# A change to a kernel

A Trainium2 kernel in raw Bass. Each change is traced through the code before it is run; then its result is given, and at the end why.

## The inputs

From the reference program:

~~~python
kernel_name = 'mk_conv_preact_d1_conv_nchw384_r2_6287c4'
_drawn_inputs = setup_inputs
def setup_inputs(seed: int=0):
    np.random.seed(seed)
    _w = jnp.asarray
    def _rec_inputs():
        import jax
        import jax.numpy as jnp
        _gk = jax.random.key(seed)
        x = -0.0001538 + 1 * jax.random.normal(jax.random.fold_in(_gk, 1), (16, 192, 32, 32), jnp.float32)
        return x
    x = _rec_inputs()
    def _L0_conv_setup():
        import jax, jax.numpy as jnp
        import numpy as np
        DIM = 192
        DIM_HEAD = 32
        NUM_HEAD = DIM // DIM_HEAD
        SCALE = DIM_HEAD ** (-0.5)
        key = jax.random.key(seed)
        k1, k2, k3, k4 = jax.random.split(key, 4)
        x = jax.random.normal(k1, (16, DIM, 32, 32), dtype=jnp.float32)
        qkv_w = jax.random.normal(k2, (3 * DIM, DIM), dtype=jnp.float32) * DIM ** (-0.5)
        proj_w = jax.random.normal(k3, (DIM, DIM), dtype=jnp.float32) * DIM ** (-0.5)
        proj_b = jax.random.normal(k4, (DIM,), dtype=jnp.float32) * 0.01
        return {'x': x, 'qkv_w': qkv_w, 'proj_w': proj_w, 'proj_b': proj_b}
    _L0_conv_all = _L0_conv_setup()
    _L0_conv_in = {k: v for k, v in _L0_conv_all.items() if k in ('qkv_w', 'proj_w', 'proj_b')}
    del _L0_conv_all
    return {'x': x, 'L0_conv_qkv_w': _L0_conv_in['qkv_w'], 'L0_conv_proj_w': _L0_conv_in['proj_w'], 'L0_conv_proj_b': _L0_conv_in['proj_b']}
def setup_inputs(seed=0):
    import zlib
    import numpy as np
    out = dict(_drawn_inputs(seed))
    spreads = {}
    factors = {'L0_conv_proj_b': 6.007}
    for name, (base, spread) in spreads.items():
        noise = np.random.default_rng([zlib.crc32(name.encode()), seed]).standard_normal(out[name].shape)
        drawn = base * np.exp(spread * noise) if base else spread * noise
        out[name] = jnp.asarray(drawn.astype(out[name].dtype))
    for name, factor in factors.items():
        out[name] = (out[name] * factor).astype(out[name].dtype)
    return out
~~~

## The kernel

This version passes the check below.

~~~python
from contextlib import ExitStack
from math import sqrt
import numpy as np
import concourse.bass as bass
from concourse import mybir
F32 = mybir.dt.float32
F16 = mybir.dt.float16
ALU = mybir.AluOpType
ACT = mybir.ActivationFunctionType
AX_X = mybir.AxisListType.X
BATCH = 16
C = 192
H = W = 32
N = H * W
HEADS = 6
D = C // HEADS
GROUPS = 32
GROUP = C // GROUPS
EPS = 1e-5
SCALE = D ** -0.5
P = 128
HALF = 512
HALVES = N // HALF
TILES = N // P
PAIRS = HEADS // 2
SLOTS = PAIRS * TILES
CB = C - P
SCORE_UNITS = 4
SCORE_BANKS = 2
MAX_BANKS = 3
MAX_UNITS = SCORE_UNITS * SLOTS // MAX_BANKS
RING = 4
PAIR_RING = 4
OM = C // 2
STACK = 3 * D
SHIFTED = STACK + 2
SHIFT = 2.0 ** 15
LIMIT = 8192.0
XHAT_MAX = sqrt(GROUP * N)
PROJ_LIMIT = 64.0
SHIFT_SLOTS = {1: 2, 9: 0, 17: 1}
MEAN_SLOT, VAR_SLOT = 3, 4
XHAT_SLOTS = (5, 6, 7, 8)
XLO_SLOT = 9
V_SLOTS = (0, 2, 8, 10)
QK_SLOTS = (12, 15, 16, 19, 20, 21)
PROJ_SLOTS = (13, 14, 18, 22)
STACK_SLOTS = {20: 0, 22: 1}
LAST_STACK_SLOT = 3
LOAD_SLOT = 9
HEADS_TAKEN = TILES
SUMS_TAKEN = TILES + 5
SUMS_SPREAD = TILES + 6
INVERTED = TILES + 7
INV_SPREAD = TILES + 8
DIVIDED = TILES + 9
MOVED = (23, 20, 20)
QUAD = 4
QUAD_ADDED = QUAD + 2
QUAD_COUNTED = QUAD + 5
STATS = 9
XHAT = 8
LO = 2
MOVE = 16
ATTN_MOVES = 4
STACK_MOVES = 6
class Step:
    def __init__(self, b, at, extras):
        self.b = b
        self.parity = at % 2
        self.attend = 0 <= at < BATCH
        self.maxima = 0 <= at + 1 < BATCH
        self.project_in = 0 <= at + 2 < BATCH
        self.tail = 0 <= at - 1 < BATCH
        self.extras = extras
    def extra(self, s):
        if s in SHIFT_SLOTS and (self.attend if SHIFT_SLOTS[s] == PAIRS - 1 else self.maxima):
            return "shift", SHIFT_SLOTS[s]
        if self.project_in and s in (MEAN_SLOT, VAR_SLOT):
            return ("mean", 0) if s == MEAN_SLOT else ("var", 0)
        if self.maxima and s in V_SLOTS:
            return "v", V_SLOTS.index(s)
        if self.project_in and s in QK_SLOTS:
            return "qk", QK_SLOTS.index(s)
        if self.tail and s in PROJ_SLOTS:
            return "proj", PROJ_SLOTS.index(s)
        return None
    def ordinal(self, slot):
        return self.extras + sum(self.extra(s) is not None for s in range(slot))
    def due(self, s, offset, every):
        at = s - offset
        if at % every == 0 and at >= 0 and self.attend:
            return [(self.b, self.parity, at // every)]
        if at % every == 0 and -SLOTS <= at < 0 and self.tail:
            return [(self.b - 1, 1 - self.parity, (at + SLOTS) // every)]
        return []
    def moved(self, s):
        return [x for p in range(PAIRS) for x in self.due(s, MOVED[p], TILES) if x[2] == p]
SPREAD = 4 * HALF // P
SETUP = 19
LOOP_FIRST, LOOP_END = 1, 13
def run_steps(eng, step):
    extras = 0
    for at in range(-2, LOOP_FIRST):
        st = Step(at, at, extras)
        step(st)
        extras = st.ordinal(SLOTS)
    per = Step(LOOP_FIRST, LOOP_FIRST, 0).ordinal(SLOTS)
    with eng.Fori(0, (LOOP_END - LOOP_FIRST) // 2) as i:
        for k in range(2):
            step(Step(2 * i + (LOOP_FIRST + k), LOOP_FIRST + k, 2 * per * i + (extras + per * k)))
    extras += per * (LOOP_END - LOOP_FIRST)
    for at in range(LOOP_END, BATCH + 1):
        st = Step(at, at, extras)
        step(st)
        extras = st.ordinal(SLOTS)
def due(count):
    return not isinstance(count, int) or count > 0
def group_norm_attention(nc, x, qkv_wT, proj_wT, proj_b, group_mean, identity, out):
    with ExitStack() as ctx:
        def sb(name, shape, dt):
            return ctx.enter_context(nc.sbuf_tensor(name, shape, dt))
        def psum(name, shape):
            return ctx.enter_context(nc.psum_tensor(name, shape, F32))
        def sem(name):
            return ctx.enter_context(nc.semaphore(name))
        scores_ps = psum("scores_ps", [P, SCORE_BANKS, HALF])
        max_ps = psum("max_ps", [P, MAX_BANKS, HALF])
        extra_ps = psum("extra_ps", [P, HALF])
        heads_ps = psum("heads_ps", [P, HALF])
        sums_ps = psum("sums_ps", [P, HALF])
        q_stack = sb("q_stack", [P, 2, HEADS, N], F16)
        k_stack = sb("k_stack", [P, 2, HEADS, N], F16)
        v_sb = sb("v_sb", [P, 2, TILES, C], F32)
        probs = sb("probs", [P, 2, RING, N], F32)
        prob_pairs = sb("prob_pairs", [P, 2, PAIR_RING, N], F32)
        xhat_a_hi = sb("xhat_a_hi", [P, 2, N], F16)
        xhat_a_lo = sb("xhat_a_lo", [P, 2, N], F16)
        xhat_b = sb("xhat_b", [P, 2, N], F16)
        xhat = sb("xhat", [P, 2, N], F32)
        x_sb = sb("x_sb", [P, 2, N], F32)
        qk_hi = sb("qk_hi", [P, 3, N], F16)
        qk_lo = sb("qk_lo", [P, 3, N], F16)
        heads_sb = sb("heads_sb", [P, 2, HALF], F32)
        sums_sb = sb("sums_sb", [P, HALF], F32)
        sums_spread = sb("sums_spread", [P, SPREAD], F32)
        inv_spread = sb("inv_spread", [P, SPREAD], F32)
        inv_rows = nc.dram_tensor("inv_rows", (4, HALF), F32, kind="Internal").ap()
        inv_sb = sb("inv_sb", [P, HALF], F32)
        heads_out = sb("heads_out", [P, HALF], F32)
        heads_hi = sb("heads_hi", [P, HALF], F16)
        heads_lo = sb("heads_lo", [P, HALF], F16)
        attn_a_hi = sb("attn_a_hi", [P, N], F16)
        attn_a_lo = sb("attn_a_lo", [P, N], F16)
        attn_b = sb("attn_b", [P, N], F16)
        x_res = sb("x_res", [OM, 2, N], F32)
        projected = sb("projected", [OM, 2, HALF], F32)
        w_f32 = prob_pairs[:, 0, 0:2, 0:3 * C]
        wp_f32 = prob_pairs[:, 0, 2:4, 0:C]
        w_abs = prob_pairs[:, 1, 0:2, 0:3 * C]
        wp_abs = prob_pairs[:, 1, 2:4, 0:C]
        w_hi = sb("w_hi", [P, 2, 3 * C], F16)
        w_lo = sb("w_lo", [P, 2, 3 * C], F16)
        wp_hi = sb("wp_hi", [P, 2, C], F16)
        wp_lo = sb("wp_lo", [P, 2, C], F16)
        bias = sb("bias", [OM, 2], F32)
        mean_a = sb("mean_a", [P, 2, P], F32)
        mean_b = sb("mean_b", [CB, 2, P], F32)
        ident = sb("ident", [P, P], F32)
        ones = sb("ones", [P, P], F32)
        l1_max = sb("l1_max", [P, 4], F32)
        unscale = sb("unscale", [P, 4], F32)
        rescale = sb("rescale", [P, 4], F32)
        proj_unscale = sb("proj_unscale", [P, 1], F32)
        exp_scale = sb("exp_scale", [P, 1], F32)
        half_stats = sb("half_stats", [P, 2, HALVES, 6], F32)
        chan_stats = sb("chan_stats", [P, 2, 2], F32)
        neg_mu = sb("neg_mu", [P, 2], F32)
        mu_off = sb("mu_off", [P, 2], F32)
        mu_off2 = sb("mu_off2", [P, 2], F32)
        chan_var = sb("chan_var", [P, 2], F32)
        var_eps = sb("var_eps", [P, 2], F32)
        minus_half = sb("minus_half", [P, 2], F32)
        rstd = sb("rstd", [P, 2], F32)
        neg_mu_rstd = sb("neg_mu_rstd", [P, 2], F32)
        half_max = sb("half_max", [P, 2, TILES, HALVES], F32)
        neg_max = sb("neg_max", [P, 2 * TILES], F32)
        shift_rows = sb("shift_rows", [2 * TILES, 2, P], F16)
        const_loaded = sem("const_loaded")
        setup = sem("setup")
        l1_ready = sem("l1_ready")
        x_loaded = sem("x_loaded")
        stats_step = sem("stats_step")
        halves_seen = sem("halves_seen")
        rstd_step = sem("rstd_step")
        xhat_ready = sem("xhat_ready")
        xlo_ready = sem("xlo_ready")
        max_filled = [sem(f"max_filled{i}") for i in range(MAX_BANKS)]
        max_read = [sem(f"max_read{i}") for i in range(MAX_BANKS)]
        extra_filled = sem("extra_filled")
        extra_freed = sem("extra_freed")
        qk_hi_ready = sem("qk_hi_ready")
        stacked = [sem(f"stacked{p}") for p in range(PAIRS)]
        neg_max_ready = sem("neg_max_ready")
        shift_step = sem("shift_step")
        shift_moved = sem("shift_moved")
        scores_ready = sem("scores_ready")
        probs_ready = sem("probs_ready")
        pairs_added = sem("pairs_added")
        heads_done = sem("heads_done")
        sums_done = sem("sums_done")
        quads_added = sem("quads_added")
        heads_taken = sem("heads_taken")
        sums_taken = sem("sums_taken")
        sums_spread_out = sem("sums_spread_out")
        inverted = sem("inverted")
        inv_gathered = sem("inv_gathered")
        inv_broadcast = sem("inv_broadcast")
        divided = sem("divided")
        heads_hi_ready = sem("heads_hi_ready")
        heads_lo_ready = sem("heads_lo_ready")
        proj_taken = sem("proj_taken")
        residual_added = sem("residual_added")
        attn_moved = sem("attn_moved")
        res_loaded = sem("res_loaded")
        y_stored = sem("y_stored")
        block = ctx.enter_context(nc.Block())
        @block.sync
        def _(sp):
            sp.dma_start(w_f32[:, 0, :], qkv_wT[0:P, :]).then_inc(const_loaded, MOVE)
            for r in range(2):
                sp.dma_start(w_f32[CB * r:CB * (r + 1), 1, :], qkv_wT[P:C, :]).then_inc(const_loaded, MOVE)
            sp.dma_start(wp_f32[:, 0, :], proj_wT[0:P, :]).then_inc(const_loaded, MOVE)
            for r in range(2):
                sp.dma_start(wp_f32[CB * r:CB * (r + 1), 1, :], proj_wT[P:C, :]).then_inc(const_loaded, MOVE)
            sp.dma_start(bias[:, :], proj_b).then_inc(const_loaded, MOVE)
            sp.dma_start(ident[:, :], identity).then_inc(const_loaded, MOVE)
            sp.dma_start(mean_a[:, 0, :], group_mean[0:P, 0:P]).then_inc(const_loaded, MOVE)
            sp.dma_start(mean_b[:, 0, :], group_mean[P:C, 0:P]).then_inc(const_loaded, MOVE)
            for r in range(2):
                to = slice(CB * r, CB * (r + 1))
                sp.dma_start(mean_a[:, 1, to], group_mean[0:P, P:C]).then_inc(const_loaded, MOVE)
                sp.dma_start(mean_b[:, 1, to], group_mean[P:C, P:C]).then_inc(const_loaded, MOVE)
            def load_x(j):
                sp.dma_start(x_sb[:, 0, :], x[j, 0:P, :]).then_inc(x_loaded, MOVE)
                for r in range(2):
                    sp.dma_start(x_sb[CB * r:CB * (r + 1), 1, :], x[j, P:C, :]).then_inc(x_loaded, MOVE)
            load_x(0)
            sp.sem_inc(y_stored, MOVE)
            def stack_pair(par, p):
                for stack, row, parts in ((q_stack, 2 * D * p, (qk_hi, qk_lo, qk_hi)),
                                          (k_stack, C + 2 * D * p, (qk_hi, qk_hi, qk_lo))):
                    for n, part in enumerate(parts):
                        sp.dma_start(stack[D * n:D * (n + 1), par, 2 * p:2 * p + 2, :],
                                     part[row % P:row % P + 2 * D, row // P, :]).then_inc(stacked[p], MOVE)
            def step(st):
                b = st.b
                for s in range(SLOTS):
                    if s == LAST_STACK_SLOT and st.maxima:
                        if st.tail:
                            sp.wait_ge(scores_ready, SCORE_UNITS * SLOTS * b)
                        stack_pair(1 - st.parity, PAIRS - 1)
                    if s > 0 and st.extra(s - 1) is not None and st.extra(s - 1)[0] == "shift":
                        p = st.extra(s - 1)[1]
                        j, par = (b, st.parity) if p == PAIRS - 1 else (b + 1, 1 - st.parity)
                        sp.wait_ge(shift_step, 2 * (PAIRS * j + p + 1))
                        for part in range(2):
                            sp.dma_start(q_stack[STACK + part:STACK + part + 1, par, 2 * p:2 * p + 2, :],
                                         shift_rows[:, part, :]).then_inc(shift_moved, MOVE)
                    for j, par, p in st.due(s, SUMS_SPREAD, TILES):
                        k = PAIRS * j + p
                        sp.wait_ge(sums_taken, k + 1)
                        sp.dma_start(sums_spread[:, :], sums_sb[0:P:D, :]
                                     ).then_inc(sums_spread_out, MOVE)
                    for j, par, p in st.due(s, INV_SPREAD, TILES):
                        k = PAIRS * j + p
                        sp.wait_ge(inverted, k + 1)
                        sp.dma_start(inv_rows[:, :].rearrange("g (q n) -> (g q) n", n=SPREAD),
                                     inv_spread[:, :]).then_inc(inv_gathered, MOVE)
                        sp.wait_ge(inv_gathered, MOVE * (k + 1))
                        sp.dma_start(inv_sb[:, :], inv_rows[:, :].unsqueeze(1).broadcast_to([4, D, HALF])
                                     ).then_inc(inv_broadcast, MOVE)
                    for j, par, p in st.moved(s):
                        if p == 0 and st.tail:
                            sp.wait_ge(residual_added, 4 * b)
                        else:
                            sp.wait_ge(heads_lo_ready, PAIRS * j + p + 1)
                        for half in range(HALVES):
                            n, rows = slice(HALF * half, HALF * (half + 1)), slice(2 * D * half, 2 * D * (half + 1))
                            for lo, (to, row) in enumerate((((attn_a_hi, 0), (attn_a_lo, 0)),
                                                            ((attn_a_hi, 2 * D), (attn_a_lo, 2 * D)),
                                                            ((attn_b, 0), (attn_b, 2 * D)))[p]):
                                sp.dma_start(to[row:row + 2 * D, n],
                                             (heads_hi, heads_lo)[lo][rows, :]).then_inc(attn_moved, MOVE)
                    if s == 4 and st.tail:
                        sp.wait_ge(y_stored, MOVE * b)
                        sp.dma_start(x_res[:, :, :],
                                     x[b - 1, :, :].rearrange("(t p) n -> p t n", p=OM)).then_inc(res_loaded, MOVE)
                    if s == LOAD_SLOT and st.project_in and not (isinstance(b, int) and b + 3 >= BATCH):
                        sp.wait_ge(xhat_ready, XHAT * (b + 3))
                        load_x(b + 3)
                    if s == SLOTS - 1 and st.tail:
                        sp.wait_ge(residual_added, 4 * b)
                        sp.dma_start(out[b - 1, :, :].rearrange("(t p) n -> p t n", p=OM),
                                     x_res[:, :, :]).then_inc(y_stored, MOVE)
                    if s in STACK_SLOTS and st.project_in:
                        p = STACK_SLOTS[s]
                        sp.wait_ge(extra_freed, st.ordinal(QK_SLOTS[3 if p == 0 else 5]) + 1)
                        if st.attend:
                            sp.wait_ge(scores_ready, SCORE_UNITS * (SLOTS * b + TILES * (p + 1)))
                        stack_pair(st.parity, p)
            run_steps(sp, step)
            sp.wait_ge(y_stored, MOVE * (BATCH + 1))
        @block.tensor
        def _(pe):
            pe.wait_ge(setup, 5)
            for i in range(4):
                ps = extra_ps[:, 0:C] if i == 3 else (scores_ps[:, i, 0:C] if i < 2 else max_ps[:, 0, 0:C])
                w = (wp_abs[:, :, :] if i == 3 else w_abs[:, :, C * i:C * (i + 1)])
                pe.matmul(ps, ones[:, :], w[:, 0, :], start=True, stop=False)
                last = pe.matmul(ps, ones[0:CB, :], w[0:CB, 1, :], start=False, stop=True)
            last.then_inc(l1_ready, 1)
            def row_max(st, s, u):
                p, tile = divmod(s, TILES)
                a, half = divmod(u, 2)
                par, h = 1 - st.parity, 2 * p + a
                turn, bank = divmod(SCORE_UNITS * s + u, MAX_BANKS)
                g = MAX_UNITS * (st.b + 1) + turn
                if tile == 0 and u == 0:
                    pe.wait_ge(stacked[p], MOVE * STACK_MOVES * (st.b + 2))
                if due(g):
                    pe.wait_ge(max_read[bank], g)
                pe.matmul(max_ps[:, bank, :], q_stack[0:STACK, par, h, P * tile:P * (tile + 1)],
                          k_stack[0:STACK, par, h, HALF * half:HALF * (half + 1)],
                          start=True, stop=True).then_inc(max_filled[bank], 1)
            def fill(st, s, part):
                kind, i = st.extra(s)
                g = st.ordinal(s)
                if part == 0 and due(g):
                    pe.wait_ge(extra_freed, g)
                last = None
                if kind == "shift" and part == 0:
                    j = st.b if i == PAIRS - 1 else st.b + 1
                    pe.wait_ge(neg_max_ready, PAIRS * j + i + 1)
                    last = pe.transpose(extra_ps[0:2 * TILES, 0:P], neg_max[:, :], ident[:, :])
                elif kind in ("mean", "var") and part == 0:
                    pe.wait_ge(stats_step, STATS * (st.b + 2) + (6 if kind == "mean" else 9))
                    for t in range(2):
                        per_chan = (chan_stats[:, 0, 0:1], chan_stats[0:CB, 1, 0:1]) if kind == "mean" else \
                            (chan_var[:, 0:1], chan_var[0:CB, 1:2])
                        pe.matmul(extra_ps[:, t:t + 1], mean_a[:, t, :], per_chan[0], start=True, stop=False)
                        last = pe.matmul(extra_ps[:, t:t + 1], mean_b[:, t, :], per_chan[1],
                                         start=False, stop=True)
                elif kind == "qk":
                    t, half = divmod(i, 2)
                    if i == 0 and part == 0:
                        pe.wait_ge(xlo_ready, LO * (st.b + 3))
                    o, n, par = slice(P * t, P * (t + 1)), slice(HALF * half, HALF * (half + 1)), st.parity
                    last = product(part, extra_ps[:, :], w_hi[:, :, o], w_lo[:, :, o], xhat_a_hi[:, par, n],
                                   xhat_a_lo[:, par, n], xhat_b[:, par, n])
                elif kind == "v":
                    par, o = 1 - st.parity, slice(2 * C, 3 * C)
                    n = slice(P * (2 * i + part), P * (2 * i + part + 1))
                    to = extra_ps[:, C * part:C * (part + 1)]
                    pe.matmul(to, xhat_a_hi[:, par, n], w_hi[:, 0, o], start=True, stop=False)
                    pe.matmul(to, xhat_a_hi[:, par, n], w_lo[:, 0, o], start=False, stop=False)
                    pe.matmul(to, xhat_a_lo[:, par, n], w_hi[:, 0, o], start=False, stop=False)
                    pe.matmul(to, xhat_b[:, par, n], w_hi[:, 1, o], start=False, stop=False)
                    second = pe.matmul(to, xhat_b[0:CB, par, n], w_lo[0:CB, 1, o], start=False, stop=True)
                    last = second if part == 1 else None
                elif kind == "proj":
                    t, half = divmod(i, 2)
                    if i == 0 and part == 0:
                        pe.wait_ge(attn_moved, MOVE * ATTN_MOVES * PAIRS * st.b)
                    o, n = slice(OM * t, OM * (t + 1)), slice(HALF * half, HALF * (half + 1))
                    last = product(part, extra_ps[0:OM, :], wp_hi[:, :, o], wp_lo[:, :, o], attn_a_hi[:, n],
                                   attn_a_lo[:, n], attn_b[:, n])
                if last is not None:
                    last.then_inc(extra_filled, 1)
            def product(part, to, hi, lo, a_hi, a_lo, b):
                if part == 0:
                    pe.matmul(to, hi[:, 0, :], a_hi, start=True, stop=False)
                    pe.matmul(to, lo[:, 0, :], a_hi, start=False, stop=False)
                    pe.matmul(to, hi[:, 0, :], a_lo, start=False, stop=False)
                    return None
                pe.matmul(to, hi[:, 1, :], b, start=False, stop=False)
                return pe.matmul(to, lo[0:CB, 1, :], b[0:CB, :], start=False, stop=True)
            def score(st, s, u):
                p, tile = divmod(s, TILES)
                a, half = divmod(u, 2)
                h, g = 2 * p + a, SCORE_UNITS * (SLOTS * st.b + s) + u
                if tile == 0 and u == 0:
                    pe.wait_ge(shift_moved, MOVE * 2 * (PAIRS * st.b + p + 1))
                if due(g - SCORE_BANKS + 1):
                    pe.wait_ge(probs_ready, g - SCORE_BANKS + 1)
                pe.matmul(scores_ps[:, u_bank(s, u), :],
                          k_stack[0:SHIFTED, st.parity, h, P * tile:P * (tile + 1)],
                          q_stack[0:SHIFTED, st.parity, h, HALF * half:HALF * (half + 1)],
                          start=True, stop=True).then_inc(scores_ready, 1)
            def weigh(b, par, s):
                p, tile = divmod(s, TILES)
                pe.wait_ge(probs_ready, SCORE_UNITS * (SLOTS * b + s + 1))
                if tile == 0 and due(PAIRS * b + p):
                    pe.wait_ge(heads_taken, PAIRS * b + p)
                for half in range(HALVES):
                    for a in range(2):
                        at, h = D * (2 * half + a), 2 * p + a
                        last = pe.matmul(heads_ps[at:at + D, :],
                                         v_sb[:, par, tile, D * h:D * (h + 1)],
                                         probs[:, a, s % RING, HALF * half:HALF * (half + 1)],
                                         start=(tile == 0), stop=(tile == TILES - 1))
                last.then_inc(heads_done, 1)
            def count(b, q):
                p, first = divmod(q, 2)
                pe.wait_ge(quads_added, 4 * (SLOTS // QUAD * b + q + 1))
                if first == 0 and due(PAIRS * b + p):
                    pe.wait_ge(sums_taken, PAIRS * b + p)
                for half in range(HALVES):
                    for a in range(2):
                        at = D * (2 * half + a)
                        last = pe.matmul(sums_ps[at:at + D, :], ones[:, 0:D],
                                         prob_pairs[:, a, (2 * q + 1) % PAIR_RING, HALF * half:HALF * (half + 1)],
                                         start=(first == 0), stop=(first == 1))
                last.then_inc(sums_done, 1)
            pe.wait_ge(setup, SETUP)
            def step(st):
                for s in range(SLOTS):
                    for u in range(SCORE_UNITS):
                        if st.attend:
                            score(st, s, u)
                        if u == 0:
                            for j, par, q in st.due(s, QUAD_COUNTED, QUAD):
                                count(j, q)
                        if u == 1:
                            if s == 0 and st.tail:
                                weigh(st.b - 1, 1 - st.parity, SLOTS - 1)
                            elif s > 0 and st.attend:
                                weigh(st.b, st.parity, s - 1)
                        if u >= 2 and st.extra(s) is not None:
                            fill(st, s, u - 2)
                        if st.maxima:
                            row_max(st, s, u)
            run_steps(pe, step)
        @block.scalar
        def _(act):
            def take(st, s):
                kind, i = s > 0 and st.extra(s - 1) or (None, 0)
                if kind in ("qk", "v", "proj"):
                    g = st.ordinal(s - 1)
                    act.wait_ge(extra_filled, g + 1)
                if kind == "qk":
                    t, half = divmod(i, 2)
                    if i == 0 and due(st.b + 2):
                        for p in range(PAIRS):
                            act.wait_ge(stacked[p], MOVE * STACK_MOVES * (st.b + 2))
                    nc.scalar.copy(qk_hi[:, t, HALF * half:HALF * (half + 1)],
                                   extra_ps[:, :]).then_inc(qk_hi_ready, 1)
                elif kind == "v":
                    nc.scalar.copy(v_sb[:, 1 - st.parity, 2 * i:2 * i + 2, :].rearrange("p t c -> p (t c)"),
                                   extra_ps[:, 0:2 * C]).then_inc(extra_freed, 1)
                elif kind == "proj":
                    if i >= 2:
                        act.wait_ge(residual_added, 4 * (st.b - 1) + i - 1)
                    elif i == 0:
                        act.wait_ge(res_loaded, MOVE * st.b)
                    nc.scalar.activation(projected[:, i % 2, :], extra_ps[0:OM, :], ACT.Identity,
                                         bias=bias[:, i // 2:i // 2 + 1], scale=proj_unscale[0:OM, 0:1]
                                         ).then_inc(extra_freed, 1)
            def split_heads(st, s):
                for j, par, p in st.due(s, DIVIDED + 1, TILES):
                    k = PAIRS * j + p
                    act.wait_ge(divided, k + 1)
                    if due(k):
                        act.wait_ge(attn_moved, MOVE * ATTN_MOVES * k)
                    nc.scalar.copy(heads_hi[:, :], heads_out[:, :]).then_inc(heads_hi_ready, 1)
            def normalise(st, k):
                t, hi, half = k // 4, k // 2 % 2, k % 2
                if k == 0:
                    act.wait_ge(rstd_step, 2 * (st.b + 3))
                    if due(st.b + 2):
                        act.wait_ge(xlo_ready, LO * (st.b + 2))
                n = slice(HALF * half, HALF * (half + 1))
                to = (xhat[:, t, n], (xhat_a_hi, xhat_b)[t][:, st.parity, n])[hi]
                nc.scalar.activation(to, x_sb[:, t, n], ACT.Identity, bias=neg_mu_rstd[:, t:t + 1],
                                     scale=rstd[:, t:t + 1]).then_inc(xhat_ready, 1)
            def copies(st, s):
                for j, par, p in st.due(s, HEADS_TAKEN, TILES):
                    k = PAIRS * j + p
                    act.wait_ge(heads_done, TILES * (k + 1))
                    if due(k - 1):
                        act.wait_ge(divided, k - 1)
                    nc.scalar.copy(heads_sb[:, (par + p) % 2, :], heads_ps[:, :]).then_inc(heads_taken, 1)
                for j, par, p in st.due(s, SUMS_TAKEN, TILES):
                    k = PAIRS * j + p
                    act.wait_ge(sums_done, 2 * (k + 1))
                    if due(k):
                        act.wait_ge(sums_spread_out, MOVE * k)
                    nc.scalar.copy(sums_sb[:, :], sums_ps[:, :]).then_inc(sums_taken, 1)
            def between(st, s, u):
                if u == 1:
                    split_heads(st, s)
                if st.project_in and s in XHAT_SLOTS and u % 2 == 1:
                    normalise(st, 2 * XHAT_SLOTS.index(s) + u // 2)
                if u == 2:
                    copies(st, s)
            def step(st):
                for s in range(SLOTS):
                    take(st, s)
                    if st.attend:
                        for u in range(SCORE_UNITS):
                            a, half = divmod(u, 2)
                            g = SCORE_UNITS * (SLOTS * st.b + s) + u
                            if u == 0 and due(SLOTS * st.b + s - RING + 1):
                                act.wait_ge(heads_done, SLOTS * st.b + s - RING + 1)
                                act.wait_ge(pairs_added, 2 * (SLOTS // 2 * st.b + (s - RING) // 2 + 1))
                            act.wait_ge(scores_ready, g + 1)
                            nc.scalar.activation(probs[:, a, s % RING, HALF * half:HALF * (half + 1)],
                                                 scores_ps[:, u_bank(s, u), :], ACT.Exp,
                                                 scale=exp_scale[:, 0:1]).then_inc(probs_ready, 1)
                            between(st, s, u)
                    else:
                        for u in range(SCORE_UNITS):
                            between(st, s, u)
            run_steps(act, step)
        @block.gpsimd
        def _(pool):
            def step(st):
                for s in range(SLOTS):
                    if st.project_in and s == VAR_SLOT:
                        pool.wait_ge(extra_freed, st.ordinal(s) + 1)
                        nc.gpsimd.tensor_tensor(rstd[:, :], var_eps[:, :], minus_half[:, :],
                                                ALU.pow).then_inc(rstd_step, 1)
                        pool.wait_ge(rstd_step, 2 * (st.b + 2) + 1)
                        nc.gpsimd.tensor_tensor(neg_mu_rstd[:, :], neg_mu[:, :], rstd[:, :],
                                                ALU.mult).then_inc(rstd_step, 1)
                    if st.project_in and s == XLO_SLOT:
                        pool.wait_ge(xhat_ready, XHAT * (st.b + 3))
                        nc.gpsimd.tensor_tensor(xhat_a_lo[:, st.parity, :], xhat[:, 0, :],
                                                xhat_a_hi[:, st.parity, :], ALU.subtract).then_inc(xlo_ready, 1)
                        pool.wait_ge(xlo_ready, 2 * (st.b + 2) + 1)
                        nc.gpsimd.tensor_tensor(xhat_b[CB:P, st.parity, :], xhat[CB:P, 1, :],
                                                xhat_b[CB:P, st.parity, :], ALU.subtract).then_inc(xlo_ready, 1)
                        pool.wait_ge(xlo_ready, 2 * (st.b + 3))
                    for j, par, p in st.due(s, DIVIDED + 2, TILES):
                        k = PAIRS * j + p
                        pool.wait_ge(heads_hi_ready, k + 1)
                        nc.gpsimd.tensor_tensor(heads_lo[:, :], heads_out[:, :], heads_hi[:, :],
                                                ALU.subtract).then_inc(heads_lo_ready, 1)
                    if st.tail and s - 1 in PROJ_SLOTS:
                        i = PROJ_SLOTS.index(s - 1)
                        t, half = divmod(i, 2)
                        pool.wait_ge(extra_freed, st.ordinal(s - 1) + 1)
                        if i == 0:
                            pool.wait_ge(res_loaded, MOVE * st.b)
                        n = slice(HALF * half, HALF * (half + 1))
                        nc.gpsimd.tensor_tensor(x_res[:, t, n], projected[:, i % 2, :], x_res[:, t, n],
                                                ALU.add).then_inc(residual_added, 1)
                    if st.attend and s % 2 == 1:
                        j = s // 2
                        for a in range(2):
                            pool.wait_ge(probs_ready, SCORE_UNITS * (SLOTS * st.b + s) + 2 * (a + 1))
                            q = SLOTS // QUAD * st.b + (j - PAIR_RING) // 2
                            if a == 0 and j % 2 == 0 and due(q + 1):
                                pool.wait_ge(quads_added, 4 * (q + 1))
                            elif a == 0 and due(q + 1):
                                pool.wait_ge(sums_done, q + 1)
                            nc.gpsimd.tensor_tensor(prob_pairs[:, a, j % PAIR_RING, :],
                                                    probs[:, a, (s - 1) % RING, :],
                                                    probs[:, a, s % RING, :], ALU.add).then_inc(pairs_added, 1)
            run_steps(pool, step)
        @block.vector
        def _(dve):
            nc.vector.memset(minus_half[:, :], -0.5)
            nc.vector.memset(k_stack[STACK:SHIFTED, :, :, :], SHIFT)
            nc.vector.memset(ones[:, :], 1.0).then_inc(setup, 1)
            dve.wait_ge(const_loaded, MOVE * 14)
            for t in range(2):
                for w, absolute in ((w_f32, w_abs), (wp_f32, wp_abs)):
                    nc.vector.scalar_tensor_tensor(out=absolute[:, t, :], in0=w[:, t, :], scalar=-1.0,
                                                   in1=w[:, t, :], op0=ALU.mult,
                                                   op1=ALU.max).then_inc(setup, 1)
            dve.wait_ge(l1_ready, 1)
            nc.vector.tensor_reduce(l1_max[:, 0:2], scores_ps[:, :, 0:C], AX_X, ALU.max).then_inc(setup, 1)
            nc.vector.tensor_reduce(l1_max[:, 2:3], max_ps[:, 0, 0:C], AX_X, ALU.max).then_inc(setup, 1)
            nc.vector.tensor_reduce(l1_max[:, 3:4], extra_ps[:, 0:C], AX_X, ALU.max).then_inc(setup, 1)
            dve.wait_ge(setup, 8)
            nc.vector.tensor_scalar(unscale[:, 0:3], l1_max[:, 0:3], XHAT_MAX / LIMIT, 1e-30,
                                    ALU.mult, ALU.max).then_inc(setup, 1)
            nc.vector.tensor_scalar(unscale[:, 3:4], l1_max[:, 3:4], 1.0 / PROJ_LIMIT, 1e-30,
                                    ALU.mult, ALU.max).then_inc(setup, 1)
            dve.wait_ge(setup, 10)
            nc.vector.reciprocal(rescale[:, :], unscale[:, :]).then_inc(setup, 1)
            nc.vector.tensor_scalar(exp_scale[:, :], unscale[:, 0:1], unscale[:, 1:2], SCALE,
                                    ALU.mult, ALU.mult)
            nc.vector.tensor_scalar(proj_unscale[:, :], unscale[:, 2:3], unscale[:, 3:4], None, ALU.mult)
            dve.wait_ge(setup, 11)
            for i in range(3):
                sec = slice(C * i, C * (i + 1))
                nc.vector.tensor_scalar(w_f32[:, :, sec], w_f32[:, :, sec], rescale[:, i:i + 1], None,
                                        ALU.mult).then_inc(setup, 1)
            nc.vector.tensor_scalar(wp_f32[:, :, :], wp_f32[:, :, :], rescale[:, 3:4], None,
                                    ALU.mult).then_inc(setup, 1)
            dve.wait_ge(setup, 15)
            nc.vector.tensor_copy(w_hi[:, :, :], w_f32[:, :, :]).then_inc(setup, 1)
            nc.vector.tensor_copy(wp_hi[:, :, :], wp_f32[:, :, :]).then_inc(setup, 1)
            dve.wait_ge(setup, 17)
            nc.vector.tensor_tensor(w_lo[:, :, :], w_f32[:, :, :], w_hi[:, :, :], ALU.subtract).then_inc(setup, 1)
            nc.vector.tensor_tensor(wp_lo[:, :, :], wp_f32[:, :, :], wp_hi[:, :, :],
                                    ALU.subtract).then_inc(setup, 1)
            def half_statistics(st, n):
                t, half = divmod(n, 2)
                if n == 0:
                    dve.wait_ge(x_loaded, MOVE * 3 * (st.b + 3))
                nc.vector.bn_stats(half_stats[:, t, half, :],
                                   x_sb[:, t, HALF * half:HALF * (half + 1)]).then_inc(stats_step, 1)
            def statistics(st):
                dve.wait_ge(stats_step, STATS * (st.b + 2) + 4)
                dve.sem_inc(halves_seen, 1)
                for t in range(2):
                    nc.vector.bn_aggr(chan_stats[:, t, :],
                                      half_stats[:, t, :, :].rearrange("p a b -> p (a b)")).then_inc(stats_step, 1)
            def row_max(st, s, u):
                p, tile = divmod(s, TILES)
                a, half = divmod(u, 2)
                k = PAIRS * (st.b + 1) + p
                turn, bank = divmod(SCORE_UNITS * s + u, MAX_BANKS)
                dve.wait_ge(max_filled[bank], MAX_UNITS * (st.b + 1) + turn + 1)
                if tile == 0 and u == 0 and due(k):
                    dve.wait_ge(neg_max_ready, k)
                nc.vector.tensor_reduce(half_max[:, a, tile, half:half + 1], max_ps[:, bank, :], AX_X,
                                        ALU.max).then_inc(max_read[bank], 1)
            def read(st, s):
                kind, i = st.extra(s)
                g = st.ordinal(s)
                if kind == "shift":
                    k = PAIRS * (st.b if i == PAIRS - 1 else st.b + 1) + i
                    dve.wait_ge(extra_filled, g + 1)
                    if due(k):
                        dve.wait_ge(shift_moved, MOVE * 2 * k)
                    turned = extra_ps[0:2 * TILES, 0:P]
                    nc.vector.tensor_scalar(shift_rows[:, 0, :], turned, 1.0 / SHIFT, None,
                                            ALU.mult).then_inc(shift_step, 1)
                    dve.wait_ge(shift_step, 2 * k + 1)
                    nc.vector.scalar_tensor_tensor(out=shift_rows[:, 1, :], in0=turned, scalar=1.0 / SHIFT,
                                                   in1=shift_rows[:, 0, :], op0=ALU.mult,
                                                   op1=ALU.subtract).then_inc(shift_step, 1)
                    dve.wait_ge(shift_step, 2 * k + 2)
                    dve.sem_inc(extra_freed, 1)
                elif kind == "mean":
                    j = st.b + 2
                    dve.wait_ge(extra_filled, g + 1)
                    nc.vector.tensor_scalar(neg_mu[:, :], extra_ps[:, 0:2], -1.0, None,
                                            ALU.mult).then_inc(extra_freed, 1)
                    dve.wait_ge(extra_freed, g + 1)
                    nc.vector.tensor_tensor(mu_off[:, :], chan_stats[:, :, 0], neg_mu[:, :],
                                            ALU.add).then_inc(stats_step, 1)
                    dve.wait_ge(stats_step, STATS * j + 7)
                    nc.vector.tensor_tensor(mu_off2[:, :], mu_off[:, :], mu_off[:, :],
                                            ALU.mult).then_inc(stats_step, 1)
                    dve.wait_ge(stats_step, STATS * j + 8)
                    nc.vector.tensor_tensor(chan_var[:, :], chan_stats[:, :, 1], mu_off2[:, :],
                                            ALU.add).then_inc(stats_step, 1)
                elif kind == "var":
                    dve.wait_ge(extra_filled, g + 1)
                    nc.vector.tensor_scalar(var_eps[:, :], extra_ps[:, 0:2], EPS, None,
                                            ALU.add).then_inc(extra_freed, 1)
                elif kind == "qk":
                    t, half = divmod(i, 2)
                    n = slice(HALF * half, HALF * (half + 1))
                    dve.wait_ge(qk_hi_ready, 6 * (st.b + 2) + i + 1)
                    nc.vector.tensor_tensor(qk_lo[:, t, n], extra_ps[:, :], qk_hi[:, t, n],
                                            ALU.subtract).then_inc(extra_freed, 1)
            def add_quad(j, q, a, half):
                n = slice(HALF * half, HALF * (half + 1))
                dve.wait_ge(pairs_added, 4 * (SLOTS // QUAD * j + q) + 3 + a)
                second = prob_pairs[:, a, (2 * q + 1) % PAIR_RING, n]
                nc.vector.tensor_tensor(second, prob_pairs[:, a, 2 * q % PAIR_RING, n], second,
                                        ALU.add).then_inc(quads_added, 1)
            def step(st):
                for s in range(SLOTS):
                    for u in range(SCORE_UNITS):
                        for half in range(HALVES):
                            for j, par, q in st.due(s, QUAD_ADDED + half, QUAD):
                                if u % 2 == 1:
                                    add_quad(j, q, u // 2, half)
                        if u == 0 and s > 0 and st.extra(s - 1) is not None:
                            read(st, s - 1)
                        if st.project_in and s < 2 and u % 2 == 0:
                            half_statistics(st, 2 * s + u // 2)
                        if st.project_in and s == 1 and u == 3:
                            statistics(st)
                        if st.maxima:
                            row_max(st, s, u)
                    for j, par, p in st.due(s, INVERTED, TILES):
                        k = PAIRS * j + p
                        dve.wait_ge(sums_spread_out, MOVE * (k + 1))
                        if due(k):
                            dve.wait_ge(inv_gathered, MOVE * k)
                        nc.vector.reciprocal(inv_spread[:, :], sums_spread[:, :]).then_inc(inverted, 1)
                    for j, par, p in st.due(s, DIVIDED, TILES):
                        k = PAIRS * j + p
                        dve.wait_ge(inv_broadcast, MOVE * (k + 1))
                        if due(k):
                            dve.wait_ge(heads_lo_ready, k)
                        nc.vector.tensor_tensor(heads_out[:, :], heads_sb[:, (par + p) % 2, :], inv_sb[:, :],
                                                ALU.mult).then_inc(divided, 1)
                    if s % TILES == TILES - 1 and st.maxima:
                        for bank in range(MAX_BANKS):
                            dve.wait_ge(max_read[bank], MAX_UNITS * (st.b + 1)
                                        + (SCORE_UNITS * (s + 1) - bank + MAX_BANKS - 1) // MAX_BANKS)
                        nc.vector.tensor_reduce(neg_max[:, :],
                                                half_max[:, :, :, :].rearrange("p a t h -> p (a t) h"),
                                                AX_X, ALU.max, negate=True).then_inc(neg_max_ready, 1)
            run_steps(dve, step)
def u_bank(s, u):
    return (SCORE_UNITS * s + u) % SCORE_BANKS
def kernel(x, L0_conv_qkv_w, L0_conv_proj_w, L0_conv_proj_b):
    import concourse.bacc as bacc
    from concourse.bass_utils import run_bass_kernel_spmd
    channel = np.arange(C) // GROUP
    paired = np.arange(C).reshape(PAIRS, 2, D).transpose(0, 2, 1).reshape(C)
    order = np.concatenate([paired, C + paired, np.arange(2 * C, 3 * C)])
    arrays = {
        "x": np.ascontiguousarray(x).reshape(BATCH, C, N),
        "qkv_wT": np.ascontiguousarray(np.asarray(L0_conv_qkv_w).T[:, order]),
        "proj_wT": np.ascontiguousarray(np.asarray(L0_conv_proj_w).T),
        "proj_b": np.ascontiguousarray(np.asarray(L0_conv_proj_b).reshape(2, OM).T),
        "group_mean": np.where(channel[:, None] == channel[None, :], np.float32(1.0 / GROUP), np.float32(0.0)),
        "identity": np.eye(P, dtype=np.float32),
    }
    nc = bacc.Bacc("TRN2", target_bir_lowering=False, num_devices=1)
    ins = [nc.dram_tensor(name, a.shape, mybir.dt.from_np(a.dtype), kind="ExternalInput").ap()
           for name, a in arrays.items()]
    out = nc.dram_tensor("out", (BATCH, C, N), F32, kind="ExternalOutput").ap()
    group_norm_attention(nc, *ins, out)
    r = run_bass_kernel_spmd(nc, [arrays], core_ids=[0])
    return r.results[0]["out"].reshape(BATCH, C, H, W)
~~~

## The check

Each version is built for the chip and then run in the instruction-level simulator with its race detector on. The run must end, and the outputs must be finite and agree with the reference within bounds. A version can fail by a data race, a semaphore race, a deadlock, NaN or inf, wrong values, a read of memory that it has not written, or a refusal by the build. The simulator fills memory that was never written with NaN and refuses most reads of bytes that still belong to an earlier tile.

## Change 1, to the kernel above

~~~diff
--- before.py
+++ after.py
@@ -39,10 +39,12 @@
 XHAT_MAX = sqrt(GROUP * N)
 PROJ_LIMIT = 64.0
 SHIFT_SLOTS = {1: 2, 9: 0, 17: 1}
-MEAN_SLOT, VAR_SLOT = 3, 4
-XHAT_SLOTS = (5, 6, 7, 8)
+STATS_AT = ((20, 1), (20, 3), (21, 1), (21, 3))
+AGGREGATE_AT = (22, 2)
+MEAN_SLOT, VAR_SLOT = 0, 2
+XHAT_AT = ((4, 1), (4, 3), (5, 3), (6, 1), (6, 3), (7, 1), (7, 3), (8, 3))
 XLO_SLOT = 9
-V_SLOTS = (0, 2, 8, 10)
+V_SLOTS = (8, 9, 10, 11)
 QK_SLOTS = (12, 15, 16, 19, 20, 21)
 PROJ_SLOTS = (13, 14, 18, 22)
 STACK_SLOTS = {20: 0, 22: 1}
@@ -71,6 +73,7 @@
         self.attend = 0 <= at < BATCH
         self.maxima = 0 <= at + 1 < BATCH
         self.project_in = 0 <= at + 2 < BATCH
+        self.measure = 0 <= at + 3 < BATCH
         self.tail = 0 <= at - 1 < BATCH
         self.extras = extras
     def extra(self, s):
@@ -101,7 +104,7 @@
 LOOP_FIRST, LOOP_END = 1, 13
 def run_steps(eng, step):
     extras = 0
-    for at in range(-2, LOOP_FIRST):
+    for at in range(-3, LOOP_FIRST):
         st = Step(at, at, extras)
         step(st)
         extras = st.ordinal(SLOTS)
@@ -189,6 +192,7 @@
         const_loaded = sem("const_loaded")
         setup = sem("setup")
         l1_ready = sem("l1_ready")
+        shift_set = sem("shift_set")
         x_loaded = sem("x_loaded")
         stats_step = sem("stats_step")
         halves_seen = sem("halves_seen")
@@ -423,6 +427,7 @@
                                          start=(first == 0), stop=(first == 1))
                 last.then_inc(sums_done, 1)
             pe.wait_ge(setup, SETUP)
+            pe.wait_ge(shift_set, 1)
             def step(st):
                 for s in range(SLOTS):
                     for u in range(SCORE_UNITS):
@@ -499,8 +504,8 @@
             def between(st, s, u):
                 if u == 1:
                     split_heads(st, s)
-                if st.project_in and s in XHAT_SLOTS and u % 2 == 1:
-                    normalise(st, 2 * XHAT_SLOTS.index(s) + u // 2)
+                if st.project_in and (s, u) in XHAT_AT:
+                    normalise(st, XHAT_AT.index((s, u)))
                 if u == 2:
                     copies(st, s)
             def step(st):
@@ -524,6 +529,7 @@
             run_steps(act, step)
         @block.gpsimd
         def _(pool):
+            nc.gpsimd.memset(k_stack[STACK:SHIFTED, :, :, :], SHIFT).then_inc(shift_set, 1)
             def step(st):
                 for s in range(SLOTS):
                     if st.project_in and s == VAR_SLOT:
@@ -541,6 +547,13 @@
                         nc.gpsimd.tensor_tensor(xhat_b[CB:P, st.parity, :], xhat[CB:P, 1, :],
                                                 xhat_b[CB:P, st.parity, :], ALU.subtract).then_inc(xlo_ready, 1)
                         pool.wait_ge(xlo_ready, 2 * (st.b + 3))
+                    for j, par, p in st.due(s, DIVIDED, TILES):
+                        k = PAIRS * j + p
+                        pool.wait_ge(inv_broadcast, MOVE * (k + 1))
+                        if due(k):
+                            pool.wait_ge(heads_lo_ready, k)
+                        nc.gpsimd.tensor_tensor(heads_out[:, :], heads_sb[:, (par + p) % 2, :], inv_sb[:, :],
+                                                ALU.mult).then_inc(divided, 1)
                     for j, par, p in st.due(s, DIVIDED + 2, TILES):
                         k = PAIRS * j + p
                         pool.wait_ge(heads_hi_ready, k + 1)
@@ -571,7 +584,6 @@
         @block.vector
         def _(dve):
             nc.vector.memset(minus_half[:, :], -0.5)
-            nc.vector.memset(k_stack[STACK:SHIFTED, :, :, :], SHIFT)
             nc.vector.memset(ones[:, :], 1.0).then_inc(setup, 1)
             dve.wait_ge(const_loaded, MOVE * 14)
             for t in range(2):
@@ -610,11 +622,11 @@
             def half_statistics(st, n):
                 t, half = divmod(n, 2)
                 if n == 0:
-                    dve.wait_ge(x_loaded, MOVE * 3 * (st.b + 3))
+                    dve.wait_ge(x_loaded, MOVE * 3 * (st.b + 4))
                 nc.vector.bn_stats(half_stats[:, t, half, :],
                                    x_sb[:, t, HALF * half:HALF * (half + 1)]).then_inc(stats_step, 1)
             def statistics(st):
-                dve.wait_ge(stats_step, STATS * (st.b + 2) + 4)
+                dve.wait_ge(stats_step, STATS * (st.b + 3) + 4)
                 dve.sem_inc(halves_seen, 1)
                 for t in range(2):
                     nc.vector.bn_aggr(chan_stats[:, t, :],
@@ -649,11 +661,10 @@
                 elif kind == "mean":
                     j = st.b + 2
                     dve.wait_ge(extra_filled, g + 1)
+                    nc.vector.tensor_tensor(mu_off[:, :], chan_stats[:, :, 0], extra_ps[:, 0:2],
+                                            ALU.subtract).then_inc(stats_step, 1)
                     nc.vector.tensor_scalar(neg_mu[:, :], extra_ps[:, 0:2], -1.0, None,
                                             ALU.mult).then_inc(extra_freed, 1)
-                    dve.wait_ge(extra_freed, g + 1)
-                    nc.vector.tensor_tensor(mu_off[:, :], chan_stats[:, :, 0], neg_mu[:, :],
-                                            ALU.add).then_inc(stats_step, 1)
                     dve.wait_ge(stats_step, STATS * j + 7)
                     nc.vector.tensor_tensor(mu_off2[:, :], mu_off[:, :], mu_off[:, :],
                                             ALU.mult).then_inc(stats_step, 1)
@@ -685,9 +696,9 @@
                                     add_quad(j, q, u // 2, half)
                         if u == 0 and s > 0 and st.extra(s - 1) is not None:
                             read(st, s - 1)
-                        if st.project_in and s < 2 and u % 2 == 0:
-                            half_statistics(st, 2 * s + u // 2)
-                        if st.project_in and s == 1 and u == 3:
+                        if st.measure and (s, u) in STATS_AT:
+                            half_statistics(st, STATS_AT.index((s, u)))
+                        if st.measure and (s, u) == AGGREGATE_AT:
                             statistics(st)
                         if st.maxima:
                             row_max(st, s, u)
@@ -697,13 +708,6 @@
                         if due(k):
                             dve.wait_ge(inv_gathered, MOVE * k)
                         nc.vector.reciprocal(inv_spread[:, :], sums_spread[:, :]).then_inc(inverted, 1)
-                    for j, par, p in st.due(s, DIVIDED, TILES):
-                        k = PAIRS * j + p
-                        dve.wait_ge(inv_broadcast, MOVE * (k + 1))
-                        if due(k):
-                            dve.wait_ge(heads_lo_ready, k)
-                        nc.vector.tensor_tensor(heads_out[:, :], heads_sb[:, (par + p) % 2, :], inv_sb[:, :],
-                                                ALU.mult).then_inc(divided, 1)
                     if s % TILES == TILES - 1 and st.maxima:
                         for bank in range(MAX_BANKS):
                             dve.wait_ge(max_read[bank], MAX_UNITS * (st.b + 1)
~~~

### Trace

1. The diff, in order.
   - Constants: `STATS_AT`, `AGGREGATE_AT` and `XHAT_AT` are new; `MEAN_SLOT, VAR_SLOT = 0, 2`; `V_SLOTS = (8, 9, 10, 11)`. Of these, `MEAN_SLOT`, `VAR_SLOT` and `V_SLOTS` set the order of `extra_ps` uses.
   - `Step.measure` is added, and `run_steps` now begins at -3.
   - Semaphore `shift_set` is added. The SHIFT memset of `k_stack[96:98]` moves from the Vector queue to GpSimd, and PE waits on it.
   - `normalise` is placed by `(s, u)`.
   - The `heads_out` multiply moves from Vector to GpSimd (`heads_sb`, `inv_sb`, `divided`).
   - `half_statistics` and `statistics` run one step earlier (`x_loaded`, `stats_step`).
   - The mean read computes `mu_off` straight from `extra_ps`, and one wait is dropped.

2. Step -3. `measure` is 0 <= 0, so true; attend, maxima, project_in and tail are false. `extra(s)` is None everywhere, so `ordinal(24)` is 0 and step -2 starts with extras 0 as before. `due` returns nothing without attend or tail. The parity is 1, and the statistics do not use it. In the loop `at` is 1 or 2 and b runs from 1 to 12. Measure is wanted up to b = 12 (image 15), and step 13 has 16 < 16, false. The first, loop and last trips agree.

3. Does the earlier measuring meet the right x? At b = -3, slot 20, Vector waits for `x_loaded` 48, which is `load_x(0)`. At b = -2 it waits for 96; SP issues `load_x(1)` at slot 9 after `xhat_ready` 8. At b = 12 it waits for 768, which is 16 images. The load of image b+3 waits for all eight normalisations of image b+2, so `x_sb` is not overwritten under a reader. Statistics of image b+3 are then done before the load of image b+4, since that load waits for its xhat, which follows its rstd.

4. `stats_step` counts for image j: four `bn_stats`, two `bn_aggr`, then mu_off, mu_off2 and chan_var, making 9. Image 0 in step -3 reaches 4 and then 6. PE in step -2 waits for 9*0+6 for the mean and 9 for the variance. Image 1 begins at slot 20 of step -2, after 9. In `statistics`, the wait for 9(b+3)+4 covers every use of the previous `chan_stats` on Vector, and PE's reads ended before `extra_filled` let Vector go on. The middle trip b = 5 gives 76 after 72 plus 4, which agrees.

5. The mean read. `mu_off` takes `chan_stats` from SBUF and `extra_ps[:, 0:2]` from PSUM. The Trainium skill's PSUM page allows a Vector instruction one PSUM tensor input, and there is one. Vector's read of `chan_stats` follows `bn_aggr` through PE's wait for +6 and `extra_filled`. Could `extra_freed` release the bank while `mu_off` still reads it? The increment sits on the later `neg_mu` instruction of a strict FIFO engine, and both read the same PSUM columns. The next `mu_off2` waits for 9j+7, which is `mu_off`'s increment. The dropped `extra_freed` wait guarded the read of `neg_mu`, which `mu_off` no longer reads. The sign is right: mean of channel minus group mean.

6. `neg_mu` against GpSimd's read for the previous image: that read precedes `rstd_step`, ACT's normalise, `xhat_ready`, the next load and `x_loaded`, on which Vector waited at slot 20 of the previous step. Ordered.

7. The memset. It writes partitions 96 and 97 only; the k DMAs write 0 to 95. PE executes `wait_ge(shift_set, 1)` before any score. `setup` never counted the removed memset, so 19 stands.

8. The multiply on GpSimd. For k, `inv_broadcast` 16(k+1) follows `inverted`, `sums_spread_out` and `sums_taken`, and ACT's `heads_taken` copy is earlier on ACT's FIFO. `heads_lo_ready` k covers the last reads of `heads_out`, ACT's included, because GpSimd waited for `heads_hi_ready` before it. Both operands lie in SBUF.

9. Can GpSimd block itself there? At p = 0 it stops at slot 17 for the broadcast that SP issues at slot 16, after Vector's reciprocal at slot 15. That needs `count` of quad 1 at PE slot 13, whose quads come from GpSimd pairs of slots 5 and 7. ACT needs the pairs of slot 17 only at slot 20. For p = 1 and 2 the multiply falls in slots 1 and 9 of the next step, with SP at slots 0 and 8. GpSimd at slot 2 waits for Vector's variance read at slot 3, which needs only PE slot 2 and earlier pairs. ACT at (4, 1) then gets `rstd_step`. No cycle appears.

10. The extra slots, by hand through `extra` in a maxima step. The shift test comes first: `if s in SHIFT_SLOTS and (... else self.maxima)`, with keys 1, 9 and 17. Mean at 0 and variance at 2 miss all of them. The v slots are 8, 9, 10 and 11.
    - s = 8 gives ("v", 0), tiles 0 and 1.
    - s = 9: `SHIFT_SLOTS[9]` is 0, not PAIRS - 1 = 2, so the condition is `self.maxima`. That is the very condition v needs. The result is ("shift", 0).
    - s = 10 gives ("v", 2), tiles 4 and 5.
    - s = 11 gives ("v", 3), tiles 6 and 7.
    
    Is ("v", 1) returned in any other step? It needs s = 9 with maxima true, and there the earlier return always wins. So it never appears, in step -1, in the loop or in step 14.

11. Does anything else write tiles 2 and 3? The only writer of `v_sb` is ACT's copy to `v_sb[:, 1 - st.parity, 2 * i:2 * i + 2, :]`, with i = 0, 2, 3. Tiles 2 and 3 of both parities stay as allocated. `ordinal` counts what `extra` returns, so `extra_filled` and `extra_freed` remain consistent with one use fewer; nothing hangs, and no engine notices the lost product.

12. The first read. Step 0, slot 3, u = 1: `weigh(0, 0, 2)` passes `probs_ready` 12 and issues a matmul whose stationary operand is `v_sb[:, 0, 2, D * h:D * (h + 1)]`. Those bytes were never written and hold the simulator's NaN fill. Left to run, every head of image 0 would accumulate NaN in `heads_ps`.

13. Weighing. The semaphore counts, the early statistics, the moved multiply and the PSUM operand close. The collision of v slot 9 with shift slot 9 is certain on every schedule. It should first be met as PE's read of unwritten `v_sb` at step 0, slot 3; a report of NaN is the same fault seen one stage later. The forecast is a read of never-written memory.

Verdict before the run: it reads memory that it has not written, or goes out of bounds (chance of passing: 2 in 100).

### Result

The version read memory that it had not written, or went out of bounds.

~~~text
RuntimeError: Attempt to read data for sbuf tensor v_sb (id: 8) accessed memory that's uninitialized
~~~

## Trying a fix

Steps 10 to 12 found it: the message's uninitialized `v_sb` is tiles 2 and 3, lost because `V_SLOTS` puts product 1 on shift slot 9. Each v product needs its own slot; 7 is unused and leaves shift, mean and variance alone. No other listed slot collides.

~~~diff
--- before.py
+++ after.py
@@ -45,5 +45,5 @@
 XHAT_AT = ((4, 1), (4, 3), (5, 3), (6, 1), (6, 3), (7, 1), (7, 3), (8, 3))
 XLO_SLOT = 9
-V_SLOTS = (8, 9, 10, 11)
+V_SLOTS = (7, 8, 10, 11)
 QK_SLOTS = (12, 15, 16, 19, 20, 21)
 PROJ_SLOTS = (13, 14, 18, 22)
~~~

All four products now appear, so ACT fills tiles 0 to 7 before the next step weighs them. `ordinal` regains one use and every engine derives its counts from it. At slot 7 the last use of `extra_ps` is the variance, freed at slot 3, and slot 8 waits for ACT's copy. What remains is a hidden fault in the moved multiply or the early statistics; their orders through `heads_lo_ready`, `residual_added` and `x_loaded` appear closed. Chance of passing: 88 in 100.

The patched version passed the check.

The run confirms that moving product 0 to slot 7 and product 1 to slot 8 removes the unwritten read; the patched version was not run on a chip. It is a cure and gives up only the four consecutive v slots. Slots 3 to 6 are also free. "At slot 7 the last use of `extra_ps` is the variance" fails in step 14, where `project_in` is false: there it is the shift at slot 1. No run tested the change's other hunks alone.

## Why change 1 failed

The deciding rule comes from the code: in `Step.extra` a slot carries one job, and the first match wins. Before the change, `V_SLOTS = (0, 2, 8, 10)` was protected by sharing no slot with the shift, mean or variance slots. A chip would be harmed too (not run): part of V is never projected, so attention would weigh whatever bytes lie there.

The trace in hindsight. The forecast was right, and for the real cause. Step 10 decided it by putting each new v slot through `extra`; steps 11 and 12 followed the lost copy to the read. Recounted: maxima holds for steps -1 to 14, `probs_ready` 12 is 4 × 3, and parity 0 is right for image 0. The message settles that `v_sb` is read unwritten; it names neither the tile nor the instruction. The patched version, with only `V_SLOTS` changed, passed, so in the simulator the earlier statistics, the multiply moved to GpSimd and the reordered mean read held, as steps 3 to 9 argued.

To carry over. When a change moves jobs in a slot table whose lookup returns only the first match, put every new slot through that lookup together with all the other tables, and confirm that each job index is still returned. Counters derived from the same lookup will not expose a dropped job.
